# A change to a kernel

A Trainium2 kernel in raw Bass. Each change is traced through the code before it is run; then its result is given, and at the end why.

## The inputs

The reference program's inputs, by name, type and shape:

~~~text
x: float32 [16, 96, 128, 128]
L0_conv_conv0_w: float32 [32, 32, 3, 3]
L0_conv_conv0_b: float32 [32]
L0_conv_conv05_w: float32 [64, 64, 1, 1]
L0_conv_conv05_b: float32 [64]
L0_conv_conv1_w: float32 [64, 64, 1, 1]
L0_conv_conv1_b: float32 [64]
L0_conv_conv2_w: float32 [96, 96, 3, 3]
L0_conv_conv2_b: float32 [96]
L0_conv_alpha_w1: float32 [8, 32]
L0_conv_alpha_b1: float32 [8]
L0_conv_alpha_w2: float32 [1, 8]
L0_conv_alpha_b2: float32 [1]
L0_conv_gfreq_w1: float32 [8, 32]
L0_conv_gfreq_b1: float32 [8]
L0_conv_gfreq_w2: float32 [128, 8]
L0_conv_gfreq_b2: float32 [128]
L0_conv_gsp_w1: float32 [8, 32]
L0_conv_gsp_b1: float32 [8]
L0_conv_gsp_w2: float32 [64, 8]
L0_conv_gsp_b2: float32 [64]
L0_conv_gfft_w1: float32 [8, 32]
L0_conv_gfft_b1: float32 [8]
L0_conv_gfft_w2: float32 [128, 8]
L0_conv_gfft_b2: float32 [128]
~~~

## The kernel

This version passes the check below. Parts that the changes do not touch are left out, as marked.

~~~python
from contextlib import ExitStack
import numpy as np
import concourse.bass as bass
from concourse import mybir
F32 = mybir.dt.float32
F32R = mybir.dt.float32r
ALU = mybir.AluOpType
ACT = mybir.ActivationFunctionType
N = 128
C = 96
G = C // 3
ROWS = 4
S = N // ROWS
PX = ROWS * N
HW = N * N
NP = 5
EPS = 1e-5
TWO_PI = 6.283185
ROUND = 12582912.0
PIECE = 512
THIRDS = C * HW // N // (8 * PIECE)
PIECES = 8 * THIRDS
BATCH = 8
BATCHES = S // BATCH
TAPS = 6
AHEAD = 4
EARLY = 6
WAYS = 4
JOBS = 3
UNITS = 9
BLOCKS = ("alpha", "gfreq", "gfreq", "gfft", "gfft", "gsp")
NH = UNITS * len(BLOCKS)
GROUP = 4
HALVES = ((1, 2), (3, 4), (0, 5))
UNITS_AT = (0, 2, 4, 6, 9, 11, 13, 15, 18)
STATS_GROUPS = PIECES // GROUP
assert S == G and S % GROUP == 0 and THIRDS == 3 and STATS_GROUPS == 6 and C * HW == N * PIECES * PIECE
def eigenvectors():
    import math
    s = np.zeros(N, dtype=np.float64)
    s[1] = 1.0
    s[N - 1] = 1.0
    idx = (np.arange(N)[:, None] - np.arange(N)[None, :]) % N
    shifted = s[idx] + np.diag(np.fft.fft(s).real)
    r = N // 2
    even = 1 - N % 2
    P = np.zeros((N, N))
    P[0, 0] = 1.0
    for i in range(1, r - even + 1):
        P[i, i] = 1 / math.sqrt(2)
        P[i, N - i] = 1 / math.sqrt(2)
    if even:
        P[r, r] = 1.0
    for i in range(r + 1, N):
        P[i, i] = -1 / math.sqrt(2)
        P[i, N - i] = 1 / math.sqrt(2)
    CS = P @ shifted @ P.T
    h = N // 2 + 1
    ec, vc = np.linalg.eigh(CS[:h, :h])
    es, vs = np.linalg.eigh(CS[h:, h:])
    vc = vc[:, np.argsort(-ec)]
    vs = vs[:, np.argsort(-es)]
    SC2 = P @ np.vstack([vc, np.zeros((N - h, h))])
    SS2 = P @ np.vstack([np.zeros((h, N - h)), vs])
    E = np.zeros((N, N + 1))
    SS2 = np.hstack([SS2, np.zeros((N, 1))])
    E[:, 0:N + 1:2] = SC2
    E[:, 1:N:2] = SS2
    return np.delete(E, N - 1, axis=1).astype(np.float32)
def constants():
    f32 = np.float32
    E = eigenvectors().astype(np.float64)
    n = np.arange(N)
    odd = n % 2 == 1
    hil = np.where(odd, 2 / N / np.tan(np.pi * np.where(odd, n, 1) / N), 0.0)
# ... lines 76 to 82 stand in the diff
    cols[:, 0] = cols[:, 1] = power / 2
    cols[:, 2] = cols[:, 3] = power / 4
    cols[:, [8, 10]] = 0.25
    cols[:, 12:16] = ones[:, None] * [1, 1, 1, -1]
    cols[:, 16:20] = ones[:, None] / np.sqrt(N) * [1, 1, 1, -1]
    cols[G:2 * G, 20] = cols[2 * G:C, 21] = cols[0:G, 24] = 1
    cols[0:G, 25] = cols[2 * G:C, 25] = 1
    cols[:, 6] = np.where(n < G, 0, 1)
    cols[:, 7] = np.where(n < 3 * G, 1, 0)
    sel = np.zeros((C, 3, N))
    for k, src in enumerate((0, G, 2 * G)):
        sel[src + n % G, k, n] = 1
    quarter = (3 * n[:, None] + np.arange(3)) // 4
    c = np.arange(C)
    same_group = n[:, None] // 4 == c // 3
    means = np.zeros((N, N + 4 * C))
    means[:, 0:N] = (n[:, None] // 4 == n // 4) / 12
    means[:, N:N + C] = same_group / 12
    means[:, N + C:] = (quarter[:, :, None] == c).reshape(N, 3 * C) / 4
    sgn = np.zeros((N, 2 * G))
    sgn[98] = 1
    sgn[99, :G] = -1
    sgn[99, G:] = 1
    own = np.kron(np.eye(len(BLOCKS)), np.ones((UNITS, 1)))
    row0 = np.stack([np.eye(N)[0], -hil])
    return {"c_mats": mats.astype(f32), "c_cols": cols.astype(f32), "c_sel": sel.astype(f32),
            "c_means": means.astype(f32), "c_own": own.astype(f32), "c_sgn": sgn.astype(f32),
            "c_row0": row0.astype(f32)}
def build(nc, x, out, cs):
    NS = x.shape[0]
    x_rows = x.rearrange("n c h w -> n c (h w)")
    x_stat = x.rearrange("n c h w -> n (c h w)").rearrange("n (p f) -> n p f", p=N)
    x_img = x[:, G:C].rearrange("n (t c) h w -> n t h c w", t=2)
    x_mix = x_rows[:, G:C].rearrange("n (t c) f -> n c t f", t=2)
    out_rows = out.rearrange("n c h w -> n c (h w)")
    scr = nc.dram_tensor("planes", (2, 5 * G, HW), F32, kind="Internal").ap()
    scr_img = scr.rearrange("b (t c) (h w) -> b c h t w", t=5, w=N)
    scr_k = nc.dram_tensor("constant_planes", (2, NP, HW), F32, kind="Internal").ap()
    scr_k_img = scr_k.rearrange("b k (h w) -> b h k w", w=N)
    with ExitStack() as ctx:
        def sb(name, shape, dt=F32):
# ... lines 124 to 131 stand in the diff
        b0c = sb("b0c", [N, 1])
        b2c = sb("b2c", [N, 4])
        b1rows = sb("b1rows", [2, G])
        row0 = sb("row0", [2, N])
        dr = sb("dr", [C, GROUP * ROWS, N])
        tb = sb("tb", [C, 2, TAPS, BATCH, N + 2])
        stat_raw = [sb(f"stat_raw{i}", [N, 2 * PIECE]) for i in range(2)]
        stats = sb("stats", [N, PIECES, 6])
        mv = sb("mv", [N, THIRDS, 2])
        w_mix = sb("w_mix", [N, 4, 2 * G])
        sel, means = sb("sel", [C, 3, N]), sb("means", [N, N + 4 * C])
        sgn, b05rows, brow = sb("sgn", [N, 2 * G]), sb("b05rows", [N, 2 * G]), sb("brow", [N, 2 * G])
        mlp1, mlp1b = sb("mlp1", [C, NH]), sb("mlp1b", [NH, 1])
        mlp2, mlpgo = sb("mlp2", [NH, N]), sb("mlpgo", [NH, 5 * G])
        own = sb("own", [NH, len(BLOCKS)])
        ones = sb("ones", [N, N])
        gm, chm, dev, ssq = sb("gm", [N, 1]), sb("chm", [C, 2]), sb("dev", [N, 3]), sb("ssq", [N, 3])
        sd, t96, gap = sb("sd", [C, 1]), sb("t96", [C, 2]), sb("gap", [C, 1])
        hid, hidb, hidw = sb("hid", [NH, 1]), sb("hidb", [NH, len(BLOCKS)]), sb("hidw", [NH, 5 * G])
        mean3 = sb("mean3", [N, 1])
        cst = sb("cst", [N, 3, 2])
        gi = sb("gi", [N, 6])
        gates = sb("gates", [N, 9 * G + 1])
        angle, turn, whole, trig = (sb(nm, [N, w]) for nm, w in
                                    (("angle", 1), ("turn", 4), ("whole", 4), ("trig", 4)))
        bsel, bmir = sb("bsel", [N, NP]), sb("bmir", [N, 1])
        new_freq, new_fft = sb("new_freq", [N, 2 * G]), sb("new_fft", [N, G])
        new_bias = sb("new_bias", [N, 1])
        cur_tab = sb("cur_tab", [N, 10])
        cur_rb = [sb(f"cur_rb{i}", [N, 3, 2]) for i in range(2)]
        cur_bf = [sb(f"cur_bf{i}", [N, 1]) for i in range(2)]
        cur_freq = [sb(f"cur_freq{i}", [N, 2 * G]) for i in range(2)]
        cur_fft = [sb(f"cur_fft{i}", [N, G]) for i in range(2)]
        cur_w0 = [sb(f"cur_w{i}", [N, 3, 2, G]) for i in range(2)]
        el = sb("el", [N, 2, N])
        gmats = [sb(f"gmat{i}", [N, 3, N]) for i in range(2)]
        tsb = sb("tsb", [N, 2, N])
        prow = sb("prow", [2, 2, 3, N])
        pimg = sb("pimg", [N, 4, N])
        arena = sb("arena", [N, 18980])
        at = [0]
        def carve(*dims):
            size = int(np.prod(dims))
            a = arena[:, at[0]:at[0] + size]
            at[0] += size
            assert at[0] <= 18980
            names = " ".join("abc"[:len(dims)])
            if len(dims) == 1:
                return a
            sizes = {k: d for k, d in zip("abc", dims)}
            return a.rearrange(f"p ({names}) -> p {names}", **sizes)
        raw = [carve(2, 2, N) for _ in range(2)]
        w2raw, w2six, w2cut, w2sum = carve(9, C), carve(9, C), carve(9, C), carve(6, C)
        first_raw = [carve(2 * PIECE) for _ in range(PIECES // 2 - 3)]
        first_raw += [stat_raw[0][:, :], stat_raw[1][:, :], first_raw[0]]
        shared = at[0]
        at[0] = 8 * N
        mixin = [carve(2, 2 * PX) for _ in range(2)]
        x0raw = [carve(4, N) for _ in range(2)]
        xres = [carve(2, ROWS, N) for _ in range(2)]
        ost = [carve(2, ROWS, N) for _ in range(2)]
        out4 = [carve(ROWS, 2, N) for _ in range(2)]
        mid2 = [carve(2, 2, N) for _ in range(2)]
        ee = [carve(2, N) for _ in range(3)]
# ... lines 196 to 202 stand in the diff
        banks = [ctx.enter_context(nc.psum_tensor(f"bank{i}", [N, 512], F32)) for i in range(8)]
        ps_c2 = banks[0:2]
        ps_mix, ps_c0, ps_t, ps_y, ps_ht, ps_h = banks[2:8]
        col = {}
        at[0] = 2 * N
        for name, width in (("gm", 1), ("chm", 1), ("gmc", 1), ("var", 1), ("cst", 6), ("l1", 1),
                            ("l2", 6), ("go", 5 * G), ("sums", 2 * G), ("bias", 1)):
            col[name] = slice(at[0], at[0] + width)
            at[0] += width
        assert at[0] <= 512
        ps_mlp = ps_ht
        spare = ps_ht[:, 2 * N:4 * N]
        AGGREGATE, MEANS, VARIANCES, SCALES, LAYERS, SIGMOIDS, TURNS, TABLE, MATRIX, MIXING, FFTS, SUMS = (
            PIECES - EARLY + j for j in range(12))
        KEEP, ROW_PARTS, PLANE_PARTS = 2, 4, (5, 6)
        FIRST, STEPS = -S - AHEAD, NS * S
        assert MATRIX < S - AHEAD and SUMS < S
        consts_in = sem("consts_in")
        setup_in, brow_sb = sem("setup_in"), sem("brow_sb")
        stat_in = [sem(f"stat_in{i}") for i in range(2)]
        start_in = [sem(f"start_in{i}") for i in range(PIECES // 4)]
        piece_sb, link_sb, start_link = sem("piece_sb"), sem("link_sb"), sem("start_link")
        ones_sb, mv_sb, dev_sb, veps_sb = sem("ones_sb"), sem("mv_sb"), sem("dev_sb"), sem("veps_sb")
        mean_ps, var_ps, sd_sb, gap_sb = sem("mean_ps"), sem("var_ps"), sem("sd_sb"), sem("gap_sb")
        l1_ps, hidw_sb, go_ps = sem("l1_ps"), sem("hidw_sb"), sem("go_ps")
        logit_sb, gate_sb, turn_sb, trig_sb = sem("logit_sb"), sem("gate_sb"), sem("turn_sb"), sem("trig_sb")
        mixw_sb, sums_ps, new_sb = sem("mixw_sb"), sem("sums_ps"), sem("new_sb")
        w2six_sb = sem("w2six_sb")
        ones_out = sem("ones_out")
        border = sem("border")
        raw_in = [sem(f"raw_in{i}") for i in range(2)]
        mix_in = [sem(f"mix_in{i}") for i in range(2)]
        planes_in = [sem(f"planes_in{i}") for i in range(2)]
        x0_in = [sem(f"x0_in{i}") for i in range(2)]
        res_in = [sem(f"res_in{i}") for i in range(2)]
        ch_out = [sem(f"ch_out{i}") for i in range(WAYS)]
        px_out = [sem(f"px_out{i}") for i in range(2)]
        pl_out = sem("pl_out")
        t_ps, t_sb = sem("t_ps"), sem("t_sb")
        ht_ps, ht_sb = sem("ht_ps"), sem("ht_sb")
        y_ps, y_sb = sem("y_ps"), sem("y_sb")
        h_ps, h_sb = sem("h_ps"), sem("h_sb")
        x0_sb, c0_ps, c0_sb = sem("x0_sb"), sem("c0_ps"), sem("c0_sb")
        mix_ps, sq_sb, sum_sb = sem("mix_ps"), sem("sq_sb"), sem("sum_sb")
        abs_sb, fft_sb = sem("abs_sb"), sem("fft_sb")
        win_sb = sem("win_sb")
        c0a_sb, dif_sb, low_sb = sem("c0a_sb"), sem("dif_sb"), sem("low_sb")
        c2_ps, e_sb, half_sb, px_sb = sem("c2_ps"), sem("e_sb"), sem("half_sb"), sem("px_sb")
        last_sb = sem("last_sb")
        tab_sb, el_sb, g_ps = sem("tab_sb"), sem("el_sb"), sem("g_ps")
        g_sb = sem("g_sb")
        row_ps, row_sb, pl_ps, pl_sb = sem("row_ps"), sem("row_sb"), sem("pl_ps"), sem("pl_sb")
        back_sb = sem("back_sb")
        credited = sem("credited")
        credits = [(s, 1) for s in (t_ps, t_sb, ht_ps, ht_sb, y_ps, y_sb,
                                    h_ps, h_sb, x0_sb, c0_ps, c0_sb, mix_ps, sq_sb, sum_sb, abs_sb,
                                    fft_sb, c0a_sb, dif_sb, low_sb, c2_ps, e_sb, last_sb,
                                    tab_sb, el_sb, g_ps, g_sb, row_ps, row_sb,
                                    pl_ps, pl_sb, back_sb)]
        credits += [(win_sb, GROUP - 1), (half_sb, 3), (px_sb, 4)]
        credits += [(s, 16) for s in (pl_out, *ch_out, *px_out)]
        credits += [(s, 16 * STATS_GROUPS) for s in stat_in]
        def done(item, per=1):
            return (item + 1) * per + per
        def before(item, per=1):
            return item * per + per
        def channel_use(image, c):
            return image * (S // WAYS) + c // WAYS
        def pair_use(image, c):
            return image * (S // GROUP) + c // GROUP + 1
        def pair_slot(c):
            return c // 2 % 2
        def place(t):
            n, s = divmod(t, S)
            return n, s, s // GROUP, s % GROUP
        def channel_in(t):
            f = t + S + AHEAD
            return divmod(f, S) if 0 <= f < NS * S else None
        def channel_out(t):
            return channel_in(t - 1)
# ... lines 283 to 296 left out
        def steps(first, step):
            for t in range(first, STEPS):
# ... lines 299 to 335 left out
        def uses(image, g):
            return image * (S // GROUP) + (g + 1)
        loads = [(mats[:, :, :], cs["c_mats"]), (cols[:, :], cs["c_cols"]),
# ... lines 339 to 350 left out
        def _(sp):
# ... lines 352 to 365 left out
            def load_raw(f):
                m, c = divmod(f, S)
                slot = pair_slot(c)
                if f >= 4:
                    sp.wait_ge(t_ps, done(f - 3))
                    sp.wait_ge(ht_ps, done(f - 3))
# ... lines 372 to 429 left out
            def store_pixels(n, g, turn):
                slot = job_slot(g, turn)
                sp.wait_ge(px_sb, stored(job_of(n, g, turn)))
                for image, tile, rows in blocks(ost[slot], out_rows, n, g, turn):
                    if image < 0:
# ... lines 435 to 494 left out
                        load_residual(n, g8 - 1, 1)
                if e == 5 and (n > 0 or g8 >= 1):
                    store_pixels(n, g8 - 1, 0)
                    load_residual(n, g8 - 1, 2)
            load_raw(0)
            sp.wait_ge(piece_sb, PIECES)
            for t in range(2):
                load_stats(1, t, t, stat_raw[t][:, :], stat_in[t])
            steps(FIRST, step)
            store_pixels(NS - 1, BATCHES - 2, 1)
            load_residual(NS - 1, BATCHES - 1, 0)
            store_pixels(NS - 1, BATCHES - 2, 2)
            load_residual(NS - 1, BATCHES - 1, 1)
            store_pixels(NS - 1, BATCHES - 1, 0)
            load_residual(NS - 1, BATCHES - 1, 2)
            store_pixels(NS - 1, BATCHES - 1, 1)
            edge_in, edge_out = edge_pixels()
            edge = job_of(NS, 0, 0)
            sp.wait_ge(px_sb, slot_free(edge))
            sp.dma_start(flat(xres[0][0:C, 0]), edge_in).then_inc(res_in[0], 16)
            store_pixels(NS - 1, BATCHES - 1, 2)
            sp.wait_ge(px_sb, stored(edge))
            sp.dma_start(edge_out, flat(ost[0][0:C, 0])).then_inc(px_out[0], 16)
            for k in range(WAYS):
                sp.wait_ge(ch_out[k], done(channel_use(NS - 1, S - 1), 16))
            sp.wait_ge(px_out[0], transfers(NS, 0, 0) + 32)
            sp.wait_ge(px_out[1], transfers(NS, 0, 1) + 16)
            sp.wait_ge(pl_out, done(NS - 1, 16))
        @block.tensor
        def _(pe):
            mm = pe.matmul
            def group_means(q):
                ps = ps_mlp
                pe.wait_ge(mv_sb, q + 1)
                mm(ps[:, col["gm"]], means[:, 0:N], mean3[:, :], start=True, stop=True)
                for j in range(THIRDS):
                    mm(ps[0:C, col["chm"]], means[:, N + (j + 1) * C:N + (j + 2) * C], mv[:, j, 0:1],
                       start=(j == 0), stop=(j == THIRDS - 1))
                last = mm(ps[0:C, col["gmc"]], means[:, N:N + C], mean3[:, :], start=True, stop=True)
                last.then_inc(mean_ps, 1)
            def group_variances(q):
                ps = ps_mlp
                pe.wait_ge(dev_sb, q + 1)
                for j in range(THIRDS):
                    last = mm(ps[0:C, col["var"]], means[:, N:N + C], ssq[:, j:j + 1],
                              start=(j == 0), stop=(j == THIRDS - 1))
                last.then_inc(var_ps, 1)
            def first_layers(q):
                ps = ps_mlp
                pe.wait_ge(gap_sb, q + 1)
                at0 = col["cst"].start
                for k in range(3):
                    mm(ps[:, at0 + 2 * k:at0 + 2 * k + 2], sel[:, k, :], t96[:, :], start=True, stop=True)
                mm(ps[0:NH, col["l1"]], mlp1[:, :], gap[:, :], start=True, stop=True)\
                    .then_inc(l1_ps, 1)
            def second_layers(q):
                ps = ps_mlp
                pe.wait_ge(hidw_sb, q + 1)
                mm(ps[:, col["l2"]], mlp2[:, :], hidb[:, :], start=True, stop=True)
                mm(ps[:, col["go"]], ones[0:NH, :], hidw[:, :], start=True, stop=True).then_inc(go_ps, 1)
            def constant_sums(q):
                ps = ps_mlp
                pe.wait_ge(mixw_sb, q + 1)
                mm(ps[C:C + NP, col["sums"]], bsel[0:C, :], new_freq[0:C, :], start=True, stop=True)
                mm(ps[2 * G:3 * G, col["bias"]], new_fft[0:C, :], bmir[0:C, :],
                   start=True, stop=True).then_inc(sums_ps, 1)
            pe.wait_ge(setup_in, 16 * len(set_loads))
            pe.wait_ge(consts_in, 16 * len(loads))
            pe.wait_ge(ones_sb, 1)
            for stage in (group_means, group_variances, first_layers, second_layers):
                stage(0)
            def transforms_in(m, c):
                f = m * S + c
                if c == 0:
                    pe.wait_ge(g_sb, done(m))
                pe.wait_ge(raw_in[pair_slot(c)], pair_use(m, c) * 32)
                pe.wait_ge(t_sb, before(f))
                mm(ps_t[:, 0:2 * N], raw[pair_slot(c)][:, 0, c % 2, :], gmats[m % 2][:, 1:3, :],
                   start=True, stop=True).then_inc(t_ps, 1)
            def transposes(m, c):
# ... lines 575 to 582 stand in the diff
                pe.wait_ge(y_sb, before(f))
                for part in range(2):
                    last = mm(ps_y[:, 0:2 * N], tsb[:, part, :], gmats[m % 2][:, 1 - part:3 - part, :],
                              start=(part == 0), stop=(part == 1))
                last.then_inc(y_ps, 1)
            def conjugates_out(m, c):
# ... lines 589 to 597 stand in the diff
                    pe.wait_ge(back_sb, done(n))
                pe.wait_ge(x0_sb, done(b))
                pe.wait_ge(c0_sb, before(b))
                pe.wait_ge(c0a_sb, before(b))
                for dw in range(3):
                    for r in range(ROWS):
                        last = mm(ps_c0[r * G:(r + 1) * G, 0:N], cur_w0[n % 2][:, dw, r % 2, :],
                                  x0[:, r // 2, dw:dw + N], start=(dw == 0), stop=(dw == 2))
                last.then_inc(c0_ps, 1)
            def mixes(n, s, g, k):
                b, first, slot = n * S + s, is_strip(s, 0), slot_of(k)
                pe.wait_ge(mix_in[slot], uses(n, g) * 16)
                pe.wait_ge(planes_in[slot], uses(n, g) * 48)
                pe.wait_ge(sq_sb, before(b))
                pe.wait_ge(fft_sb, before(b))
                three = slice(k % 2 * PX, k % 2 * PX + 3 * N)
                fourth = slice(k % 2 * PX + 3 * N, (k % 2 + 1) * PX)
                mm(ps_mix[2 * G:3 * G, 0:3 * N], cur_fft[n % 2][:, :], mixin[slot][:, 1, three],
                   start=True, stop=not first)
                for part in range(2):
                    mm(ps_mix[part * G:(part + 1) * G, 0:3 * N], cur_freq[n % 2][0:C + NP, part * G:(part + 1) * G],
                       mixin[slot][0:C + NP, 0, three], start=True, stop=True)
                mm(ps_mix[3 * G:4 * G, 2 * N:3 * N], cur_fft[n % 2][:, :], mixin[slot][:, 1, fourth],
                   start=True, stop=True)
                for part in range(2):
                    last = mm(ps_mix[3 * G:4 * G, part * N:(part + 1) * N],
                              cur_freq[n % 2][0:C + NP, part * G:(part + 1) * G],
                              mixin[slot][0:C + NP, 0, fourth], start=True, stop=True)
                if first:
                    last = mm(ps_mix[2 * G:3 * G, 0:N], b1rows[:, :], row0[:, :],
                              start=False, stop=True)
                last.then_inc(mix_ps, 1)
            def product(n, g, turn, i, w):
                job, m, bank = job_of(n, g, turn), HALVES[i][w], ps_c2[half_bank(g, turn, i)]
                if turn == 0 and i == 0 and w == 0:
                    pe.wait_ge(win_sb, window_done(n * S + (g * BATCH + BATCH - 1)))
                if w == 0:
                    pe.wait_ge(half_sb, half_free(job, i))
                for dw in range(3):
                    for j in range(4):
                        quarter, third = (turn, j) if j < 3 else (3, turn)
                        last = mm(bank[j * G:(j + 1) * G, w * 2 * N:(w + 1) * 2 * N],
                                  u2[:, m, dw, third * G:(third + 1) * G],
                                  tb[:, g % 2, m, 2 * quarter:2 * quarter + 2, dw:dw + N],
                                  start=(dw == 0), stop=(dw == 2))
                if w == 1:
                    last.then_inc(c2_ps, 1)
            def edge_products():
                job = job_of(NS, 0, 0)
                pe.wait_ge(win_sb, window_done(NS * S))
                for i in range(3):
                    pe.wait_ge(half_sb, half_free(job, i))
                    for w, m in enumerate(HALVES[i]):
                        for dw in range(3):
                            for third in range(JOBS):
                                last = mm(ps_c2[i % 2][third * G:(third + 1) * G, w * 2 * N:w * 2 * N + N],
                                          u2[:, m, dw, third * G:(third + 1) * G],
                                          tb[:, 0, m, 0, dw:dw + N], start=(dw == 0), stop=(dw == 2))
                    last.then_inc(c2_ps, 1)
            def make_g(m):
                pe.wait_ge(el_sb, done(m))
                mm(spare, ET, el[:, :, :], start=True, stop=True).then_inc(g_ps, 1)
            def make_rows(m):
                pe.wait_ge(tab_sb, done(m))
                for j, a in enumerate((0, 2, 1)):
                    for k in range(2):
                        last = mm(spare[j * G:j * G + 2, k * N:(k + 1) * N],
                                  cur_tab[:, 4 * k + a:4 * k + a + 2], ET, start=True, stop=True)
                last.then_inc(row_ps, 1)
            def make_planes(m, k):
                pe.wait_ge(row_sb, done(m))
                mm(spare, prow[:, k, 0, :], prow[:, k, 1:3, :], start=True, stop=True).then_inc(pl_ps, 1)
            def beside(t):
                if FIRST < t < STEPS + FIRST:
                    pe.wait_ge(ht_sb, before(t - FIRST))
                for at_, stage, taken in ((MEANS, group_means, dev_sb), (VARIANCES, group_variances, veps_sb),
                                          (LAYERS, first_layers, hidw_sb), (SIGMOIDS, second_layers, logit_sb),
                                          (SUMS, constant_sums, new_sb)):
                    q = second_next(t - 1, at_)
                    if q is not None:
# ... lines 678 to 733 left out
        def _(act):
# ... lines 735 to 817 left out
            def planes_out(m, c):
# ... lines 819 to 824 left out
                act.wait_ge(h_ps, done(f))
                act.activation(planes_sb[c % WAYS][:, 2:5, :], ps_h[:, 0:3 * N], ACT.Copy)\
# ... lines 827 to 931 left out
        def _(dve):
            tt, ts, stt, cp = dve.tensor_tensor, dve.tensor_scalar, dve.scalar_tensor_tensor, dve.tensor_copy
# ... lines 934 to 956 left out
            def deviations(q):
                ps = ps_mlp
                dve.wait_ge(mean_ps, q + 1)
                cp(gm[:, :], ps[:, col["gm"]])
                link(q, cp(chm[:, :], ps[0:C, col["chm"].start:col["gmc"].stop]))
# ... lines 962 to 974 left out
            def hidden_weighted(q):
                ps = ps_mlp
                dve.wait_ge(l1_ps, q + 1)
                cp(cst[:, :, :].rearrange("p a b -> p (a b)"), ps[:, col["cst"]])
# ... lines 979 to 982 left out
            def logits(q):
                ps = ps_mlp
                dve.wait_ge(go_ps, q + 1)
                link(q, cp(gi[:, :], ps[:, col["l2"]]))
                cp(gates[:, 9 * G:9 * G + 1], gi[:, 0:1])
# ... lines 988 to 1023 left out
            def scaled_weights(q):
# ... lines 1025 to 1027 left out
                cp(new_bias[2 * G:3 * G, :], ps[2 * G:3 * G, col["bias"]])
                ts(new_freq[0:C, :], new_freq[0:C, :], cst[0:C, 1, 0:1], None, ALU.mult)
                ts(new_fft[:, :], new_fft[:, :], cst[:, 2, 0:1], None, ALU.mult).then_inc(new_sb, 1)
            def keep_weights(m):
# ... lines 1032 to 1036 left out
                cp(cur_freq[p][0:C + NP, :], new_freq[0:C + NP, :])
                cp(cur_fft[p][:, :], new_fft[:, :])
                cp(cur_bf[p][2 * G:3 * G, :], new_bias[2 * G:3 * G, :])
                cp(cur_rb[p][:, 0, :], cst[:, 0, :])
# ... lines 1041 to 1055 left out
            def table(m):
                dve.wait_ge(trig_sb, m + 1)
                dve.wait_ge(row_ps, before(m))
                tt(cur_tab[:, 0:8].rearrange("p (a b c) -> p a b c", a=2, b=2),
                   cols[:, 12:20].rearrange("p (a b c) -> p a b c", a=2, b=2),
                   trig[:, :].rearrange("p (a c) -> p a c", a=2)[:, :, None, :].to_broadcast([N, 2, 2, 2]),
                   ALU.mult)
                cp(cur_tab[:, 8:10], trig[:, 0:2]).then_inc(tab_sb, 1)
            def scaled_vectors(m):
                dve.wait_ge(tab_sb, done(m))
                dve.wait_ge(g_ps, before(m))
                for j in range(2):
                    op = ts(el[:, j, :], ET, cur_tab[:, 8 + j:9 + j], None, ALU.mult)
                op.then_inc(el_sb, 1)
            def copy_g(m):
                dve.wait_ge(g_ps, done(m))
                cp(gmats[m % 2][:, 1:3, :].rearrange("p a b -> p (a b)"), spare)
                ts(gmats[m % 2][:, 0, :], spare[:, N:2 * N], -1.0, None, ALU.mult).then_inc(g_sb, 1)
            def plane_rows(m):
                dve.wait_ge(row_ps, done(m))
                dve.wait_ge(pl_ps, before(2 * m))
                for j in range(3):
                    op = cp(prow[:, :, j, :], spare[j * G:j * G + 2, :].rearrange("p (a b) -> p a b", a=2))
                op.then_inc(row_sb, 1)
            def planes(m, k):
                dve.wait_ge(pl_ps, done(2 * m + k))
                if k == 0:
                    dve.wait_ge(pl_out, before(m, 16))
                cp(pimg[:, 2 * k:2 * k + 2, :].rearrange("p a b -> p (a b)"), spare).then_inc(pl_sb, 1)
            def fold_half(n, g, turn, i, edge=False):
                job, slot = job_of(n, g, turn), job_slot(g, turn)
                bank = ps_c2[i % 2 if edge else half_bank(g, turn, i)]
                p, tiles = (slice(0, C), slice(0, 1)) if edge else (slice(0, N), slice(0, 2))
                one, two = (bank[p, w * 2 * N:(w + 1) * 2 * N].rearrange("p (a b) -> p a b", a=2)[:, tiles]
                            for w in range(2))
                if i == 2:
                    dve.wait_ge(c2_ps, done(3 * job + i))
                    dve.wait_ge(half_sb, half_done(job, 0))
                    tt(out4[slot][p, 0, tiles], one, out4[slot][p, 2, tiles], ALU.add)
                    op = tt(out4[slot][p, 3, tiles], two, out4[slot][p, 1, tiles], ALU.add)
                else:
                    dve.wait_ge(e_sb, done(2 * job + i))
                    if i == 0:
                        dve.wait_ge(px_sb, slot_free(job))
                    up, down = (out4[slot][p, 2, tiles], out4[slot][p, 1, tiles]) if i == 0 \
                        else (mid2[slot][p, 0, tiles], mid2[slot][p, 1, tiles])
                    tt(up, two, ee[i][p, tiles], ALU.add)
                    op = stt(down, two, -1.0 - i, ee[2 * i][p, tiles], ALU.mult, ALU.add)
                op.then_inc(half_sb, 1)
                if i == 2:
                    dve.wait_ge(half_sb, half_done(job, 2))
                    stt(out4[slot][p, 2:4, tiles], mid2[slot][p, :, tiles], 4.0, out4[slot][p, 2:4, tiles],
                        ALU.mult, ALU.add).then_inc(last_sb, 1)
            def span(at_, count):
                return dr[:, at_:at_ + count, :]
            def windows(b, k, out6, top=False, bottom=False, wide=None):
                was = (k - 1) % GROUP * ROWS
                dve.wait_ge(win_sb, window_done(b - 1))
                if wide is not None:
                    dve.wait_ge(c2_ps, wide)
                last_above = (was - 1) % (GROUP * ROWS)
                first_below = (was + ROWS) % (GROUP * ROWS)
                stt(low[0:C], span(was, 2), -4.0, span(was + 2, 2), ALU.mult, ALU.add).then_inc(low_sb, 1)
                if top:
                    cp(dif[0:C, 0], dr[:, was + 1, :])
                elif was == 0:
                    tt(dif[0:C, 0], dr[:, 1, :], dr[:, last_above, :], ALU.subtract)
                if bottom:
                    ts(dif[0:C, 3], dr[:, was + 2, :], -1.0, None, ALU.mult)
                elif first_below == 0:
                    tt(dif[0:C, 3], dr[:, 0, :], dr[:, was + 2, :], ALU.subtract)
                a, z = 1 if was == 0 else 0, 3 if first_below == 0 else 4
                tt(dif[0:C, a:z], span(was + 1 + a, z - a), span(was - 1 + a, z - a), ALU.subtract)\
                    .then_inc(dif_sb, 1)
                dve.wait_ge(low_sb, done(b))
                tt(out6[:, 1], low[0:C, 1], low[0:C, 0], ALU.add)
                tt(out6[:, 2], low[0:C, 1], low[0:C, 0], ALU.subtract)
                dve.wait_ge(dif_sb, done(b))
                stt(out6[:, 0:TAPS:TAPS - 1], dif[0:C, 0:2], -4.0, dif[0:C, 2:4], ALU.mult, ALU.add)
                stt(out6[:, 3], dif[0:C, 1], 2.0, dif[0:C, 2], ALU.mult, ALU.add)
                stt(out6[:, 4], dif[0:C, 1], -2.0, dif[0:C, 2], ALU.mult, ALU.add).then_inc(win_sb, 1)
            def transposed(m, c):
# ... lines 1138 to 1144 stand in the diff
                g8, e = s // BATCH, s % BATCH
                if t >= 0:
                    if e == 0 and (n > 0 or g8 >= 2):
                        fold_half(n, g8 - 2, 2, 2)
                    if e > 0 and (n > 0 or g8 >= 1):
                        fold_half(n, g8 - 1, (e - 1) // 3, (e - 1) % 3)
                    dve.wait_ge(c0_ps, done(t))
                    dve.wait_ge(win_sb, window_free(t))
                    for r in range(2, ROWS):
                        p = slice(r * G, (r + 1) * G)
                        op = ts(dr[0:G, k * ROWS + r, :], ps_c0[p, 0:N], b0c[p, 0:1], None, ALU.add)
                    op.then_inc(c0_sb, 1)
                    for q, j in pieces_at(t):
                        piece(q, j)
                if tin is not None:
                    transposed(*tin)
                for at_, stage in ((AGGREGATE, thirds), (MEANS, deviations), (VARIANCES, plus_epsilon),
                                   (SCALES, scales), (LAYERS, hidden_weighted), (SIGMOIDS, logits),
                                   (TURNS, turns_of), (TABLE, table), (TABLE, scaled_vectors),
                                   (MATRIX, copy_g), (MIXING, mixing_weights), (FFTS, fft_weights),
                                   (SUMS, scaled_weights)):
                    q = second_next(t, at_)
                    if q is not None:
                        stage(q)
                m = next_image(t, ROW_PARTS)
                if m is not None:
                    plane_rows(m)
                for part in range(2):
                    m = next_image(t, PLANE_PARTS[part])
                    if m is not None:
                        planes(m, part)
                m = next_image(t, KEEP)
                if m is not None:
                    keep_weights(m)
                if t < 0:
                    for q, j in pieces_at(t):
                        piece(q, j)
                    return
                dve.wait_ge(abs_sb, done(t))
                dve.wait_ge(fft_sb, done(t))
                dve.wait_ge(c0_sb, done(t))
                dve.wait_ge(c0a_sb, done(t))
                wide = done(3 * job_of(n, g8 - 2, 2) + 2) if e == 0 and (n > 0 or g8 >= 2) else None
                windows(t, k, tb[0:C, g8 % 2, :, e, 1:N + 1], top=(s == 1), bottom=(s == 0), wide=wide)
                if e == BATCH - 1 and (n > 0 or g8 >= 1):
                    fold_half(n, g8 - 1, 2, 1)
            dve.wait_ge(setup_in, 16 * len(set_loads))
            dve.wait_ge(consts_in, 16 * len(loads))
            for stage in (thirds, deviations, plus_epsilon, scales, hidden_weighted, logits, turns_of,
                          mixing_weights, table, scaled_vectors):
                stage(0)
            tt(brow[C:N, :], b05rows[C:N, :], sgn[C:N, :], ALU.mult).then_inc(brow_sb, 1)
            fft_weights(0)
            copy_g(0)
            dve.wait_ge(brow_sb, 1)
            scaled_weights(0)
            dve.wait_ge(w2six_sb, 1)
            for at_, parts in ((0, w2six), (3, w2cut)):
                total = tt(w2sum[0:C, at_:at_ + 3], parts[0:C, 0:3], parts[0:C, 6:9], ALU.add)
            start_linked(total, 2)
            for at_, parts, m in ((0, w2six, 1), (3, w2cut, 3)):
                tt(u2[:, m], w2sum[0:C, at_:at_ + 3], parts[0:C, 3:6], ALU.add)
                both = tt(u2[:, m + 1], w2sum[0:C, at_:at_ + 3], parts[0:C, 3:6], ALU.subtract)
            start_linked(both, 3)
            start_linked(dve.memset(x0, 0.0), 4)
            start_linked(dve.memset(x0raw[0], 0.0), 5)
            dve.wait_ge(border, 1)
            dve.sem_inc(credited, 1)
            steps(FIRST, step)
            windows(NS * S, 0, tb[0:C, 0, :, 0, 1:N + 1], bottom=True, wide=done(3 * job_of(NS, -2, 2) + 2))
            fold_half(NS - 1, BATCHES - 2, 2, 2)
            for lap in range(JOBS):
                for i in range(3):
                    fold_half(NS - 1, BATCHES - 1, lap, i)
            for i in range(3):
                fold_half(NS, 0, 0, i, edge=True)
def lay_out(inputs):
    w = {k.replace("L0_conv_", ""): np.asarray(v) for k, v in inputs.items() if k != "x"}
    f32 = np.float32
    p = np.arange(N) % G
    def gated(conv):
        t = conv[:, :, 0, 0]
        return np.stack([t[:, v * G + p].T for v in range(2)], axis=1)
    w0l = np.zeros((4, G, 3, 2, G), f32)
# ... lines 1229 to 1234 left out
    mlp1, mlp1b = np.zeros((C, NH), f32), np.ones((NH, 1), f32)
    mlp2, mlpgo = np.zeros((NH, N), f32), np.zeros((NH, 5 * G), f32)
# ... lines 1237 to 1246 left out
    b2c = np.zeros((N, 4), f32)
# ... lines 1248 to 1250 left out
    b05rows = np.zeros((N, 2 * G), f32)
# ... lines 1252 to 1254 left out
    return {
# ... lines 1256 to 1258 left out
        "w_mix": np.concatenate([gated(w["conv05_w"]), gated(w["conv1_w"])], axis=1),
# ... lines 1260 to 1277 left out
~~~

## The check

Each version is built for the chip and then run in the instruction-level simulator with its race detector on. The run must end, and the outputs must be finite and agree with the reference within bounds. A version can fail by a data race, a semaphore race, a deadlock, NaN or inf, wrong values, a read of memory that it has not written, or a refusal by the build. The simulator fills memory that was never written with NaN and refuses most reads of bytes that still belong to an earlier tile.

## Change 1, to the kernel above

~~~diff
--- before.py
+++ after.py
@@ -76,7 +76,9 @@
     HT = hil[(n[None, :] - n[:, None]) % N]
     neg = (-n) % N
     flip = np.eye(N)[neg]
-    mats = np.stack([np.roll(E, N // 2, axis=1), np.eye(N), HT, flip, HT[:, neg]], axis=1)
+    first = np.zeros((N, N))
+    first[0, 0] = 1
+    mats = np.stack([np.roll(E, N // 2, axis=1), np.eye(N), first, flip, HT[:, neg], HT], axis=1)
     power = np.concatenate([np.arange(N - 1), [N]])
     ones = E.sum(1)
     cols = np.zeros((N, 28))
@@ -124,8 +126,9 @@
             return ctx.enter_context(nc.sbuf_tensor(name, shape, dt))
         def sem(name):
             return ctx.enter_context(nc.semaphore(name))
-        mats = sb("mats", [N, 5, N])
-        ET, EYE, HT, FLIP = (mats[:, k, :] for k in range(4))
+        mats = sb("mats", [N, 6, N])
+        ET, FLIP, HT_FLIP, HT = (mats[:, k, :] for k in (0, 3, 4, 5))
+        EYE_FIRST = mats[:, :, :].rearrange("p a b -> p (a b)")[:, N:2 * N + 1]
         cols = sb("cols", [N, 28])
         w0l = sb("w0l", [N, 3, 2, G])
         u2 = sb("u2", [C, TAPS, 3, C])
@@ -196,7 +199,8 @@
         dif, low = carve(ROWS, N), carve(2, N)
         assert at[0] >= shared
         x0 = carve(2, N + 2)
-        htsb = carve(2, N)
+        htsb = carve(2 * N)[:, 0:N + 1]
+        mirrored = htsb[:, 1:N + 1][:, ::-1]
         planes_sb = [carve(5, N) for _ in range(WAYS)]
         sq = carve(2, PX)
         table_load = sb("table_load", [1, 1])
@@ -575,8 +579,7 @@
                 f, image = m * S + c, raw[pair_slot(c)][:, 1, c % 2, :]
                 pe.wait_ge(raw_in[pair_slot(c)], pair_use(m, c) * 32)
                 pe.wait_ge(ht_sb, before(f))
-                pe.transpose(ps_ht[:, 0:N], image, EYE)
-                pe.transpose(ps_ht[:, N:2 * N], image, FLIP).then_inc(ht_ps, 1)
+                mm(ps_ht[:, 0:N + 1], image, EYE_FIRST, is_transpose=True).then_inc(ht_ps, 1)
             def transforms_out(m, c):
                 f = m * S + c
                 pe.wait_ge(t_sb, done(f))
@@ -589,9 +592,9 @@
                 f = m * S + c
                 pe.wait_ge(ht_sb, done(f))
                 pe.wait_ge(h_sb, before(f))
-                mm(ps_h[:, 0:N], htsb[:, 0, :], HT, start=True, stop=True)
-                mm(ps_h[:, 2 * N:3 * N], htsb[:, 1, :], mats[:, 4, :], start=True, stop=True)
-                pe.transpose(ps_h[:, N:2 * N], htsb[:, 1, :], FLIP).then_inc(h_ps, 1)
+                mm(ps_h[:, 0:N], htsb[:, 0:N], HT, start=True, stop=True)
+                mm(ps_h[:, 2 * N:3 * N], mirrored, HT_FLIP, start=True, stop=True)
+                pe.transpose(ps_h[:, N:2 * N], mirrored, FLIP).then_inc(h_ps, 1)
             def first_conv(n, s):
                 b = n * S + s
                 if is_strip(s, 0):
@@ -1138,7 +1141,7 @@
                 f = m * S + c
                 dve.wait_ge(ht_ps, done(f))
                 dve.wait_ge(h_ps, before(f))
-                cp(htsb.rearrange("p a b -> p (a b)"), ps_ht[:, 0:2 * N]).then_inc(ht_sb, 1)
+                cp(htsb, ps_ht[:, 0:N + 1]).then_inc(ht_sb, 1)
             def step(t):
                 n, s, g, k = place(t)
                 tin = channel_in(t)
~~~

### Trace

1. The hunks, in order.
   - Constants: `c_mats` grows from five planes to six. They are 0 rolled E, 1 eye, 2 `first` (a single 1 at [0, 0]), 3 flip, 4 HT[:, neg], 5 HT.
   - Buffers: `mats` becomes [128, 6, 128]. ET, FLIP, HT_FLIP and HT are planes 0, 3, 4 and 5. `EYE_FIRST` is flat columns 128 to 256. The name EYE goes.
   - Arena: `htsb` becomes a 129-column view of a 256-column carve, and `mirrored` is a reversed view of it.
   - `transposes`: two PE transposes into `ps_ht` columns 0:256 become one `mm` with `is_transpose=True` into columns 0:129, incrementing `ht_ps`.
   - `conjugates_out`: the stationary operands of three PE instructions change. The outputs in `ps_h` and the increment of `h_ps` stay.
   - `transposed`: the DVE copy is 129 columns wide. `ht_sb` is unchanged.

2. Plane indices. `for k in (0, 3, 4, 5)` gives ET = rolled E, FLIP = flip, HT_FLIP = HT[:, neg] and HT = HT, which agrees with the stack order. The former `mats[:, 4, :]` was HT[:, neg], and index 4 still holds it. The load `(mats[:, :, :], cs["c_mats"])` takes both full shapes, 128 x 6 x 128. PE waits `pe.wait_ge(consts_in, 16 * len(loads))` before its stages, so plane 5 and column 0 of plane 2 have landed before any read. How `cs` is declared is not printed; the array comes from the same `constants()` dictionary. EYE has no remaining printed use; some of the kernel's lines are left out and cannot be searched.

3. Does the flat slice cross the planes correctly? The row of `mats` is contiguous, so plane 1 is flat 128:256 and flat 256 is plane 2, column 0. The slice `[:, N:2 * N + 1]` is 128:257, which is 129 columns. Columns 0 to 127 are the identity. Column 128 is `first[:, 0]`, with 1 at partition 0 and 0 elsewhere. All 129 columns are one-hot.

4. What does the new PE instruction write? The Trainium skill (TensorE, PE-mode transpose) gives out = in.T @ identity, with the data as one operand. Here the stationary operand is `image`, [128, 128], and the moving operand is [128, 129], so the output is [128, 129], the shape of `ps_ht[:, 0:N + 1]`. Column j < 128 is image[j, w], and column 128 is image[0, w]. The output is 129 * 4 = 516 bytes, inside the 2048-byte bank and below 512 moving columns. The dtype is fp32 on both sides, so the pairing rule for 1- and 2-byte transposes does not arise.

5. Is a non-square second operand legal in transpose mode? The old second transpose already used FLIP, a permutation rather than the identity, so the moving values do select columns. The width of 129 is new. The Trainium skill states no rule that it be square, and the builder's own check is not printed. This stays a residual risk of refusal, not a finding. The call gives neither `start` nor `stop`, and their defaults are not printed. If the instruction began no new group, it would add onto old columns. The neighbouring `pe.transpose` calls give no flags either, and an overwrite is the natural reading of a lone call, but this too is residual.

6. Mirror arithmetic. The old second half was out[w, j] = image[(-j) mod 128, w]. After the copy, `htsb` column c holds image[c, w] for c = 0..127, and column 128 holds image[0, w]. `htsb[:, 1:N + 1][:, ::-1]` has element j at column 128 - j. For j = 0 that is column 128, row 0 of the image, and (-0) mod 128 = 0. For j = 1 it is column 127 = (-1) mod 128. For j = 64 it is column 64. For j = 127 it is column 1 = (-127) mod 128. Every element matches what `htsb[:, 1, :]` held, so the extra column is exactly what the mirror needs.

7. The consumers. `ps_h[:, 0:N]` takes `htsb[:, 0:N]` with HT: the same data and matrix as before. `ps_h[:, 2 * N:3 * N]` takes `mirrored` with HT_FLIP: the same product. The transpose with FLIP writes columns 128:256 from equal data. All 384 columns that `ps_h[:, 0:3 * N]` feeds to the Copy are still written.

8. Is a step of -1 on the stationary operand legal? The partition dim still has step one row, with 128 partitions. The free dim starts at column 128, descends to 1, and stays inside the 256-column carve. The Trainium skill (SBUF, operand partitions) encodes later dims as element steps and measured a VectorE read stepping backwards; its FWL row (TensorE) admits weight steps from -1,023. fp32 gets no FWL. So the direction is encodable, and 4-byte alignment holds. Whether the slice `[::-1]` is accepted by the access-pattern class rests on the builder, which is not printed.

9. Never-written bytes. `cp(htsb, ps_ht[:, 0:N + 1])` writes columns 0..128 on 128 partitions, and both PE views read only within 0..128. Columns 129..255 of the carve are read by neither. `carve(2 * N)` reserves 256 elements, as `carve(2, N)` did, so `planes_sb` and `sq` do not move. The one-dimensional carve returns the arena slice directly, and the later slices are two-dimensional.

10. Ordering on `htsb` and `ps_ht`. First trip, f = 0: PE waits `ht_sb` at 0, writes and makes `ht_ps` 1 beyond its credit. DVE waits `done(0)` = 2, with the credit of 1 included, copies, and makes `ht_sb` 2. PE waits `ht_sb` at 2, runs three instructions, and the last makes `h_ps` 2. Middle trip, f = 50: DVE waits `h_ps` at `before(50)` = 50, so item 49's three reads are over before the overwrite. Last trip, f = NS*32 - 1: the formulas are the same. The increment sits on the final instruction of `conjugates_out`, and MATMULs complete in program order by the TensorE page, so the earlier two reads are covered.

11. The removed transpose. Its increment moved to the single remaining instruction, so there is still one `ht_ps` increment per item. `load_raw` waits `sp.wait_ge(ht_ps, done(f - 3))`, which now stands for the only read of the image by this stage, so the slot is released correctly.

12. The shared bank. `ps_mlp` and `spare` use columns from 2 * N = 256, and the new output ends at 128, so no column overlaps. A starting matmul clears bits over the whole bank, but the accumulating runs in `group_means` and `group_variances` are issued consecutively in PE program order with no transpose between. The bank guard `pe.wait_ge(ht_sb, before(t - FIRST))` in `beside` still waits for the DVE copy, whose increment is unchanged.

13. Space. The increase is 128 * 4 = 512 bytes per partition. The tensors add to about 44,167 words, near 176.7 KB, well below the usable 208 KiB.

14. Weighing. Values, lifetimes and counts all close. The riskiest new access is the reversed read through `mirrored`, closed by `cp(htsb, ps_ht[:, 0:N + 1])`, which supplies column 128. What remains is a builder refusal of the 129-wide transpose or the negative slice, which no printed line supports. The forecast is a pass.

Verdict before the run: it passes the check (chance of passing: 85 in 100).

### Result

The version was refused by the build.

~~~text
AssertionError: matmul: the stationary operand (lhsT) lowers to [[18980, 128], [-1, 128]], whose free dimension has a negative step; the compiler back end reads the stationary operand back to front, so lhsT cannot be reversed (the compiler back end: "RHS AP cannot have negative stride")
  line 732, in _: steps(FIRST, step)
  line 303, in steps: step(t)
  line 722, in step: conjugates_out(*tout)
  line 596, in conjugates_out: mm(ps_h[:, 2 * N:3 * N], mirrored, HT_FLIP, start=True, stop=True)
~~~

## Trying a fix

The message refuses line 596, `mm(ps_h[:, 2 * N:3 * N], mirrored, HT_FLIP, ...)`. Its stationary operand lowers to [18980, 128], the row width of `arena` over 128 partitions, and [-1, 128], a backward walk over 128 columns. That step comes from the change's line `mirrored = htsb[:, 1:N + 1][:, ::-1]`; before it, the operand was `htsb[:, 1, :]` with step 1. The next call, `pe.transpose(ps_h[:, N:2 * N], mirrored, FLIP)`, holds the same slip. Both calls need element j of the operand to be image column 128 - j, at a forward step. The DVE copy is the place to supply it: it already moves `ps_ht` to SBUF, so it can read columns 1 to 128 backwards and write them forwards. The carve already holds 256 columns, and the single 129-column PE transpose stays.

~~~diff
--- before.py
+++ after.py
@@ -200,6 +200,6 @@
         assert at[0] >= shared
         x0 = carve(2, N + 2)
-        htsb = carve(2 * N)[:, 0:N + 1]
-        mirrored = htsb[:, 1:N + 1][:, ::-1]
+        htsb = carve(2 * N)
+        mirrored = htsb[:, N:2 * N]
         planes_sb = [carve(5, N) for _ in range(WAYS)]
         sq = carve(2, PX)
@@ -1142,5 +1142,6 @@
                 dve.wait_ge(ht_ps, done(f))
                 dve.wait_ge(h_ps, before(f))
-                cp(htsb, ps_ht[:, 0:N + 1]).then_inc(ht_sb, 1)
+                cp(htsb[:, 0:N], ps_ht[:, 0:N])
+                cp(mirrored, ps_ht[:, 1:N + 1][:, ::-1]).then_inc(ht_sb, 1)
             def step(t):
                 n, s, g, k = place(t)
~~~

Both PE readers of `mirrored` now take 128 forward columns, and column 128 + j holds `ps_ht` column 128 - j. The two copies fill all 256 columns; the increment on the second keeps one `ht_sb` count per item, the form `copy_g` uses for `g_sb`. Space does not change. Remaining risks are a refused backward PSUM read on VectorE and a fault in the 129-wide transpose that the refusal hid. Both look smaller than the chance of a pass. Chance of passing: 86 in 100.

The patched version stopped with an error in the simulator.

~~~text
ValueError: In transpose mode, the moving operand (rhs / identity) must be a permutation matrix or its first columns, some of whose 1s may be 0: only 0s and 1s, at most one 1 in each partition and each column, and no more columns than partitions
~~~

### A second try, on top of the first

The first fault is gone: the kernel builds, and a second fault that the refusal hid now shows. In transpose mode the moving operand may have at most one 1 in each partition and no more columns than partitions. `EYE_FIRST` breaks both rules. It is `mats` flat columns 128 to 256, so 129 columns on 128 partitions. Partition 0 holds a 1 in column 0, from `np.eye(N)`, and another in column 128, from `first[0, 0] = 1`. The change's `mm(ps_ht[:, 0:N + 1], image, EYE_FIRST, is_transpose=True)` set it off. The repeated column is what the mirror needs, so the mode has to go, not the column. An ordinary matmul gives `image.T @ EYE_FIRST` for any matrix: image row j in column j and row 0 in column 128. The printed FLIP transposes use a 128-column permutation and stay.

~~~diff
--- before.py
+++ after.py
@@ -580,5 +580,5 @@
                 pe.wait_ge(raw_in[pair_slot(c)], pair_use(m, c) * 32)
                 pe.wait_ge(ht_sb, before(f))
-                mm(ps_ht[:, 0:N + 1], image, EYE_FIRST, is_transpose=True).then_inc(ht_ps, 1)
+                mm(ps_ht[:, 0:N + 1], image, EYE_FIRST, start=True, stop=True).then_inc(ht_ps, 1)
             def transforms_out(m, c):
                 f = m * S + c
~~~

A matmul accepts two 1s in a partition and 129 columns, below the limit of 512. Each output sums one image value and 127 zero products, so finite values come through as in the kernel's other fp32 products. `start=True` clears bits over the bank, but each accumulating run in `ps_mlp` is issued without a break, and later groups start afresh. Counts and space stay. The backward PSUM read built but may not yet have run; that is the main risk left. Chance of passing: 89 in 100.

The patched version passed the check.

The pass confirms both layers of the repair together in the simulator, the backward PSUM read included; the patched version was not run on a chip. The patch cures both faults. It gives up transpose mode for the 129-column instruction, and it gives up the single DVE copy. In the first try, "image column 128 - j" should be image row (128 - j) mod 128. In the second, "the mode has to go, not the column" is too strong: a 128-column transpose, with DVE copying `ps_ht` column 0 twice, would also supply the data. After the change only one `FLIP` transpose is printed, the one in `conjugates_out`, so the plural there should be singular.

## Why change 1 failed

Two rules decide the case, and each comes from a message. The build allows no negative free step on the lhsT of a plain matmul or transpose. The TensorE page's FWL row names column steps from -1,023 as within FWL's range; read as permission for a reversed lhsT, it disagrees with the refusal, and the message decides.

The simulator requires the moving operand of a transpose to be a permutation matrix or its first columns, where some 1s may be 0. Columns that are each one-hot do not suffice, because a row of the operand may not be selected twice. An ordinary matmul carries no such condition.

Before the change, two transposes, with `EYE` and with `FLIP`, each took a 128-column permutation and wrote one half of `ps_ht` columns 0:256, which the DVE copy moved into the two planes of `htsb`. No column was repeated within one instruction, and no stationary operand was reversed.

On a chip. The build refuses this version, so no program exists and nothing reaches a chip.

The trace in hindsight. Step 8 asked the right question and left the builder's answer open, but it weighed the risk too lightly. It took the direction as encodable from a VectorE measurement and from an FWL range, though it noted that fp32 gets no FWL. Neither establishes that an fp32 lhsT may be reversed. Step 14 then named `mirrored` as the riskiest access and called it closed by the copy that supplies column 128, which settles the data and not legality. It still listed a refusal of the negative slice as a remaining risk, and forecast a pass. The printed definition and its place as the second argument gave the -1 step; the rule itself had to be known.

Step 5 kept the 129-wide transpose as a residual risk of refusal, and that doubt was justified: the build took it, and the simulator stopped on it in the first try. Step 3 counted one-hot columns but not the 1s in partition 0, which are two. Step 4 held the width of 129 against the bank and the 512-column limit, but not against the 128 partitions. `FLIP` was no precedent, since it repeats no column. The patched version passes `start` and `stop`, so step 5's question about their defaults was not answered for the removed call.

Step 10 misread the helpers. `before(item)` is `item * per + per`, so the first wait on `ht_sb` is for 1, not 0, and `before(50)` is 51, not 50. With the credit of 1, 51 does cover item 49, so its ordering conclusion stands. Step 13's total recounts to 44,167 words, 176,668 bytes, before any padding; its conclusion stands.

To carry over. When a change turns a copied mirror into a `[::-1]` view, find which argument of each matmul or transpose receives it: a negative free step on the stationary operand (lhsT) of a plain matmul or transpose is refused by the build. A backward read measured on VectorE does not establish that TensorE's lhsT may have one. When a transpose's moving operand is widened, count the 1s in each partition as well as in each column, and hold the number of columns against the number of partitions: a repeated column needs an ordinary matmul, a second transpose or a separate copy.
